# A change to a kernel

A Trainium2 kernel in raw Bass. Each change is traced through the code before it is run; then its result is given, and at the end why.

## The inputs

From the reference program:

~~~python
kernel_name = 'mk_conv_seq_d2_conv_nhwc256_4ca787'
~~~

The reference program's inputs, by name, type and shape:

~~~text
x: float32 [4, 64, 256, 256]
L0_conv_z: float32 [1, 256, 33]
L0_conv_Xw1: float32 [33, 64]
L0_conv_Xb1: float32 [64]
L0_conv_Xw2: float32 [64, 64]
L0_conv_Xb2: float32 [64]
L0_conv_Xw3: float32 [64, 64]
L0_conv_Xb3: float32 [64]
L0_conv_Xwo: float32 [64, 64]
L0_conv_Xfreq: float32 [1, 64]
L0_conv_Yw1: float32 [33, 64]
L0_conv_Yb1: float32 [64]
L0_conv_Yw2: float32 [64, 64]
L0_conv_Yb2: float32 [64]
L0_conv_Yw3: float32 [64, 64]
L0_conv_Yb3: float32 [64]
L0_conv_Ywo: float32 [64, 64]
L0_conv_Yfreq: float32 [1, 64]
L0_conv_bias: float32 [64]
L1_conv_weights: float32 [64, 256, 256]
L1_conv_gamma: float32 [64]
L1_conv_beta: float32 [64]
~~~

## The kernel

This version passes the check below.

~~~python
import math
from contextlib import ExitStack
import concourse.bass as bass
import numpy as np
from concourse import mybir
F32 = mybir.dt.float32
F32R = mybir.dt.float32r
ALU = mybir.AluOpType
ACT = mybir.ActivationFunctionType
P = 128
BLOCKS = 2
SIDE = P * BLOCKS
EMB = 33
ORDER = 64
PAD = P + SIDE
BN_EPS = 1e-5
COL_W2, COL_W3, COL_WO = 0, P, 2 * P
COL_BIAS, COL_FREQ = 3 * P, 3 * P + 3
COL_DECAY = 3 * P + 4
COL_CHAN = COL_DECAY + SIDE
ROUND_MAGIC = 1.5 * 2.0 ** 23
TWO_PI_BELOW = float(np.nextafter(np.float32(2.0 * math.pi), np.float32(0.0)))
UNROLL = 8
LOAD_AHEAD = 4
LAG_W, LAG_U, LAG_Z, LAG_RED = 2, 2, 3, 4
LAG_MEAN, LAG_VAR, LAG_NORM = 6, 7, 8
LAG_LOAD_W, LAG_LOAD_X, LAG_STORE = 2, 3, LOAD_AHEAD + LAG_NORM + 1
class Step:
    def __init__(self, body, place):
        self.body, self.place = body, place
    def static(self):
        return isinstance(self.body, int)
    def number(self, offset=0):
        return self.body * UNROLL + (self.place + offset)
    def channel(self, offset=0):
        return self.body * (UNROLL // 2) + (self.place // 2 + offset)
    def trail(self, lag):
        return Step(self.body, self.place - lag)
    def first_of_channel(self):
        return self.place % 2 == 0
    def half(self):
        return self.place % 2
    def slot(self, n):
        return self.place % n
    def ring(self, n):
        return self.place // 2 % n
    def turn(self, n):
        return self.body * (UNROLL // (2 * n)) + (self.place // 2 // n + 1)
def run_steps(engine, pairs, fill, last_lag, stage):
    for s in range(fill):
        stage(Step(s // UNROLL, s % UNROLL))
    with engine.Fori(fill // UNROLL, pairs // UNROLL) as body:
        for place in range(UNROLL):
            stage(Step(body, place))
    for s in range(pairs, pairs + last_lag + 1):
        stage(Step(s // UNROLL, s % UNROLL))
def build(nc, x, xt, wt, zt, w1, params, out):
    CH, IMGS = xt.shape[0], xt.shape[2]
    PAIR = IMGS // 2
    PAIRS = CH * 2
    assert IMGS == 4 and PAIRS % UNROLL == 0
    GROUPS = IMGS * BLOCKS
    XR = 4
    NPARAM = params.shape[1]
    def active(st):
        return not st.static() or 0 <= st.number() < PAIRS
    def starts(st):
        return st.first_of_channel() and active(st)
    def wait(eng, sem, st, offset):
        if not st.static() or st.number(offset) > 0:
            eng.wait_ge(sem, st.number(offset))
    def wait_chan(eng, sem, st, offset):
        if not st.static() or st.channel(offset) > 0:
            eng.wait_ge(sem, st.channel(offset))
    with ExitStack() as ctx:
        def sb(name, shape, dt=F32):
            return ctx.enter_context(nc.sbuf_tensor(name, shape, dt))
        def ps(name, shape):
            return ctx.enter_context(nc.psum_tensor(name, shape, F32))
        def sem(name):
            return ctx.enter_context(nc.semaphore(name))
        pad_dram = nc.dram_tensor("filters_padded", [CH, 5, PAD], F32, kind="Internal")
        par = sb("par", [P, NPARAM])
        zt_sb = sb("zt_sb", [EMB, SIDE])
        w1_sb = sb("w1_sb", [EMB, P])
        arg = sb("arg", [P, SIDE])
        turns = sb("turns", [P, SIDE])
        hid = sb("hid", [P, SIDE])
        part = sb("part", [P, SIDE])
        freq_turns = sb("freq_turns", [P, 1])
        filt = sb("filt", [P, 3, PAD])
        ones = sb("ones", [P, P])
        minus_half = sb("minus_half", [P, 1])
        xt_sb = sb("xt_sb", [P, XR, IMGS, BLOCKS, SIDE])
        x_sb = sb("x_sb", [P, 2, 2, BLOCKS, PAIR, SIDE])
        xh = sb("xh", [P, 4, PAIR, BLOCKS, SIDE], F32R)
        xl = sb("xl", [P, 4, PAIR, BLOCKS, SIDE], F32R)
        toep = sb("toep", [P, XR, 2, 2, SIDE], F32R)
        toep_whole = sb("toep_whole", [P, XR, P])
        uh = sb("uh", [P, 2, BLOCKS, PAIR, SIDE], F32R)
        ul = sb("ul", [P, 2, BLOCKS, PAIR, SIDE], F32R)
        z_sb = sb("z_sb", [P, XR, 2, BLOCKS, PAIR, SIDE])
        zh = sb("zh", [P, 2, BLOCKS, PAIR, SIDE], F32R)
        zl = sb("zl", [P, 2, BLOCKS, PAIR, SIDE], F32R)
        w_sb = sb("w_sb", [P, 2, BLOCKS, SIDE])
        wh = sb("wh", [P, 2, BLOCKS, SIDE], F32R)
        wl = sb("wl", [P, 2, BLOCKS, SIDE], F32R)
        products = sb("products", [P, 2, BLOCKS, PAIR, SIDE], mybir.dt.bfloat16)
        red = sb("red", [P, XR, GROUPS])
        stat = sb("stat", [P, XR, GROUPS, 6])
        mv = sb("mv", [P, XR, 2])
        dev = sb("dev", [P, XR, 1])
        spread = sb("spread", [P, XR, 1])
        mean = sb("mean", [P, XR, 1])
        veps = sb("veps", [P, XR, 1])
        rstd = sb("rstd", [P, XR, 1])
        gain = sb("gain", [P, XR, 1])
        spacer = sb("spacer", [P, 1])
        centred = sb("centred", [P, XR, GROUPS])
        shift0 = sb("shift0", [P, XR, GROUPS])
        shift = sb("shift", [P, XR, GROUPS])
        ps_u = ps("ps_u", [P, BLOCKS, PAIR, SIDE])
        ps_z = ps("ps_z", [P, BLOCKS, PAIR, SIDE])
        ps_c = ps("ps_c", [P, BLOCKS, PAIR, SIDE])
        ps_mean = ps("ps_mean", [P, 512])
        ps_var = ps("ps_var", [P, 512])
        params_landed = sem("params_landed")
        const_ready = sem("const_ready")
        layer_done = sem("layer_done")
        reduced = sem("reduced")
        hid_ready = sem("hid_ready")
        filt_ready = sem("filt_ready")
        filt_stored = sem("filt_stored")
        xt_landed = [sem(f"xt_landed{i}") for i in range(XR)]
        x_landed = [sem(f"x_landed{i}") for i in range(2)]
        t_landed = [sem(f"t_landed{i}") for i in range(XR)]
        w_landed = [sem(f"w_landed{i}") for i in range(2)]
        xh_ready = sem("xh_ready")
        xl_ready = sem("xl_ready")
        wh_ready = sem("wh_ready")
        wl_ready = sem("wl_ready")
        u_done = sem("u_done")
        uh_ready = sem("uh_ready")
        ul_ready = sem("ul_ready")
        y_done = sem("y_done")
        z_ready = sem("z_ready")
        zh_ready = sem("zh_ready")
        zl_ready = sem("zl_ready")
        c_done = sem("c_done")
        bn_ready = sem("bn_ready")
        red_ready = sem("red_ready")
        shifted = sem("shifted")
        mv_ready = sem("mv_ready")
        mean_done = sem("mean_done")
        dev_ready = sem("dev_ready")
        spread_ready = sem("spread_ready")
        var_done = sem("var_done")
        veps_ready = sem("veps_ready")
        rstd_ready = sem("rstd_ready")
        gain_ready = sem("gain_ready")
        centred_ready = sem("centred_ready")
        shift0_ready = sem("shift0_ready")
        shift_ready = sem("shift_ready")
        norm_done = sem("norm_done")
        stored = [[sem(f"stored{i}_{h}") for h in range(2)] for i in range(XR)]
        def chan_value(kind, st):
            return par[:, bass.ds(st.channel(COL_CHAN + kind * CH), 1)]
        block = ctx.enter_context(nc.Block())
        @block.sync
        def _(sp):
            sp.dma_start(zt_sb[:, :], zt).then_inc(params_landed, 16)
            sp.dma_start(w1_sb[:, :], w1).then_inc(params_landed, 16)
            sp.dma_start(par[:, :], params).then_inc(params_landed, 16)
            def load_xt(m, slot):
                sp.dma_start(xt_sb[:, slot, :, :, :].rearrange("p b k h -> p (b k h)"),
                             xt[m, :, :, :, :].rearrange("p b k h -> p (b k h)"))\
                    .then_inc(xt_landed[slot], 16)
            def load_x(m, slot):
                sp.dma_start(x_sb[:, slot, :, :, :, :].rearrange("p c k b w -> p (c k b w)"),
                             x[m, :, :, :, :, :].rearrange("p c k b w -> p (c k b w)"))\
                    .then_inc(x_landed[slot], 16)
            def load_w(m, slot):
                sp.dma_start(w_sb[:, slot, :, :].rearrange("p k w -> p (k w)"),
                             wt[m, :, :, :].rearrange("p k w -> p (k w)"))\
                    .then_inc(w_landed[slot], 16)
            def load_toeplitz(m, slot):
                src = bass.AP(pad_dram, m * (5 * PAD) + 1, [[1, P], [PAD, 4], [1, SIDE]])
                sp.dma_start(toep[:, slot, :, :, :].bitcast(F32).rearrange("p f q a -> p (f q) a"), src)\
                    .then_inc(t_landed[slot], 16)
                src = bass.AP(pad_dram, m * (5 * PAD) + (4 * PAD + 1), [[1, P], [1, P]])
                sp.dma_start(toep_whole[:, slot, :], src).then_inc(t_landed[slot], 16)
            load_xt(0, 0)
            load_w(0, 0)
            load_xt(1, 1)
            sp.wait_ge(filt_ready, 3)
            for f in range(2):
                sp.dma_start(pad_dram[:, 2 * f:2 + 3 * f, :].rearrange("c q n -> c (q n)"),
                             filt[f * CH:(f + 1) * CH, 0:2 + f, :].rearrange("c q n -> c (q n)"))\
                    .then_inc(filt_stored, 16)
            sp.wait_ge(filt_stored, 32)
            def stage(st):
                done = st.trail(LAG_STORE)
                if active(done):
                    m, slot, h = done.channel(), done.ring(XR), done.half()
                    wait(sp, norm_done, done, 1)
                    sp.dma_start(out[m, :, h, :, :, :].rearrange("p k b w -> p (k b w)"),
                                 z_sb[:, slot, h, :, :, :].rearrange("p k b w -> p (k b w)"))\
                        .then_inc(stored[slot][h], 16)
                if starts(st):
                    m, slot = st.channel(), st.ring(XR)
                    wait(sp, y_done, st, -2 * XR + 2)
                    load_toeplitz(m, slot)
                    if not (st.static() and m < 2):
                        load_xt(m, slot)
                ws = st.trail(LAG_LOAD_W)
                if starts(ws) and not (ws.static() and ws.channel() < 1):
                    wait_chan(sp, wl_ready, ws, -1)
                    load_w(ws.channel(), ws.ring(2))
                xs = st.trail(LAG_LOAD_X)
                if starts(xs):
                    wait(sp, z_ready, xs, -2)
                    load_x(xs.channel(), xs.ring(2))
            run_steps(sp, PAIRS, 2 * UNROLL, LAG_STORE, stage)
            for i in range(XR):
                for h in range(2):
                    sp.wait_ge(stored[i][h], 16 * (CH // XR))
        @block.gpsimd
        def _(pool):
            nc.gpsimd.memset(filt[:, :, 0:P], 0.0).then_inc(const_ready, 1)
            nc.gpsimd.memset(ones[:, :], 1.0 / P).then_inc(const_ready, 1)
            nc.gpsimd.memset(minus_half[:, :], -0.5).then_inc(const_ready, 1)
            pool.wait_ge(const_ready, 3)
            def stage(st):
                co = st.trail(LAG_NORM)
                if starts(co):
                    r = co.ring(XR)
                    wait_chan(pool, veps_ready, co, 1)
                    nc.gpsimd.tensor_tensor(rstd[:, r], veps[:, r], minus_half[:, :], ALU.pow)\
                        .then_inc(rstd_ready, 1)
                    wait_chan(pool, rstd_ready, co, 1)
                    nc.gpsimd.tensor_tensor(gain[:, r], rstd[:, r], chan_value(1, co), ALU.mult)\
                        .then_inc(gain_ready, 1)
                    wait_chan(pool, dev_ready, co, 1)
                    nc.gpsimd.tensor_tensor(centred[:, r], red[:, r],
                                            mean[:, r].broadcast_to([P, GROUPS]), ALU.subtract)\
                        .then_inc(centred_ready, 1)
                    wait_chan(pool, gain_ready, co, 1)
                    wait_chan(pool, centred_ready, co, 1)
                    nc.gpsimd.tensor_tensor(shift0[:, r], centred[:, r],
                                            gain[:, r].broadcast_to([P, GROUPS]), ALU.mult)\
                        .then_inc(shift0_ready, 1)
                    wait_chan(pool, shift0_ready, co, 1)
                    nc.gpsimd.tensor_tensor(shift[:, r], shift0[:, r],
                                            chan_value(2, co).broadcast_to([P, GROUPS]), ALU.add)\
                        .then_inc(shift_ready, 1)
                if active(st):
                    wait(pool, xh_ready, st, 1)
                    r, h = st.ring(XR), st.half()
                    nc.gpsimd.tensor_tensor(xl[:, st.slot(4)], xt_sb[:, r, PAIR * h:PAIR * (h + 1)],
                                            xh[:, st.slot(4)].bitcast(F32), ALU.subtract)\
                        .then_inc(xl_ready, 1)
                ws = st.trail(LAG_W)
                if starts(ws):
                    r = ws.ring(2)
                    wait_chan(pool, wh_ready, ws, 1)
                    nc.gpsimd.tensor_tensor(wl[:, r], w_sb[:, r], wh[:, r].bitcast(F32),
                                            ALU.subtract).then_inc(wl_ready, 1)
                zs = st.trail(LAG_Z)
                if active(zs):
                    wait(pool, zh_ready, zs, 1)
                    r, h = zs.ring(XR), zs.half()
                    nc.gpsimd.tensor_tensor(zl[:, zs.slot(2)], z_sb[:, r, h],
                                            zh[:, zs.slot(2)].bitcast(F32), ALU.subtract)\
                        .then_inc(zl_ready, 1)
            run_steps(pool, PAIRS, UNROLL, LAG_NORM + 1, stage)
        @block.scalar
        def _(act):
            for layer in range(3):
                act.wait_ge(reduced, 3 * layer + 4)
                nc.scalar.activation(hid[:, :], part[:, :], ACT.Sin, scale=TWO_PI_BELOW)\
                    .then_inc(hid_ready, 1)
            def stage(st):
                if active(st):
                    r, h = st.ring(XR), st.half()
                    if h == 0:
                        act.wait_ge(xt_landed[r], st.turn(XR) * 16)
                    wait(act, u_done, st, -3)
                    nc.scalar.activation(xh[:, st.slot(4)], xt_sb[:, r, PAIR * h:PAIR * (h + 1)],
                                         ACT.Copy).then_inc(xh_ready, 1)
                ws = st.trail(LAG_W)
                if starts(ws):
                    r = ws.ring(2)
                    act.wait_ge(w_landed[r], ws.turn(2) * 16)
                    wait(act, c_done, ws, -2)
                    nc.scalar.activation(wh[:, r], w_sb[:, r], ACT.Copy).then_inc(wh_ready, 1)
                us = st.trail(LAG_U)
                if active(us):
                    wait(act, u_done, us, 1)
                    wait(act, y_done, us, -1)
                    nc.scalar.activation(uh[:, us.slot(2)], ps_u[:, :, :, :], ACT.Copy)\
                        .then_inc(uh_ready, 1)
                no = st.trail(LAG_NORM)
                if active(no):
                    if no.first_of_channel():
                        wait_chan(act, shift_ready, no, 1)
                    r, h = no.ring(XR), no.half()
                    for k in range(BLOCKS):
                        for b in range(PAIR):
                            g = (h * BLOCKS + k) * PAIR + b
                            last = nc.scalar.activation(z_sb[:, r, h, k, b], z_sb[:, r, h, k, b], ACT.Identity,
                                                        bias=shift[:, r, g:g + 1], scale=gain[:, r])
                    last.then_inc(norm_done, 1)
                zs = st.trail(LAG_Z)
                if active(zs):
                    wait(act, z_ready, zs, 1)
                    wait(act, c_done, zs, -1)
                    r, h = zs.ring(XR), zs.half()
                    nc.scalar.activation(zh[:, zs.slot(2)], z_sb[:, r, h],
                                         ACT.Copy).then_inc(zh_ready, 1)
            run_steps(act, PAIRS, UNROLL, LAG_NORM, stage)
        @block.tensor
        def _(pe):
            def mm(o, a, b, start, stop):
                return nc.tensor.matmul(o, a, b, start=start, stop=stop)
            pe.wait_ge(params_landed, 48)
            mm(ps_u[:, 0, 0, :], w1_sb[:, :], zt_sb[:, :], True, True).then_inc(layer_done, 1)
            for layer, col in enumerate((COL_W2, COL_W3, COL_WO)):
                pe.wait_ge(hid_ready, layer + 1)
                mm(ps_u[:, 0, 0, :], par[:, col:col + P], hid[:, :], True, True).then_inc(layer_done, 1)
            pe.wait_ge(filt_ready, 1)
            pe.wait_ge(const_ready, 3)
            def stage(st):
                us = st.trail(LAG_U)
                if active(us):
                    r = us.ring(XR)
                    if us.first_of_channel():
                        pe.wait_ge(t_landed[r], us.turn(XR) * 32)
                    wait(pe, xl_ready, us, 1)
                    wait(pe, ul_ready, us, 0)
                    s = us.slot(4)
                    for h in range(BLOCKS):
                        rows = slice(P * h, P * (h + 1))
                        for b in range(PAIR):
                            o = ps_u[:, h, b, :]
                            mm(o, xh[:, s, b, 0, rows], toep[:, r, 1, 0, :], True, False)
                            mm(o, xh[:, s, b, 0, rows], toep[:, r, 1, 1, :], False, False)
                            mm(o, xl[:, s, b, 0, rows], toep[:, r, 1, 0, :], False, False)
                            last = mm(o[:, P:SIDE], xt_sb[:, r, PAIR * us.half() + b, 1, rows],
                                      toep_whole[:, r, :], False, True)
                    last.then_inc(u_done, 1)
                zs = st.trail(LAG_Z)
                if active(zs):
                    wait(pe, ul_ready, zs, 1)
                    wait(pe, z_ready, zs, 0)
                    s, r = zs.slot(2), zs.ring(XR)
                    for a in range(BLOCKS):
                        for h in range(a + 1):
                            cols = slice(P * (a - h), P * (a - h + 1))
                            t_h, t_l = toep[:, r, 0, 0, cols], toep[:, r, 0, 1, cols]
                            mm(ps_z[:, a], t_h, uh[:, s, h], h == 0, False)
                            mm(ps_z[:, a], t_h, ul[:, s, h], False, False)
                            last = mm(ps_z[:, a], t_l, uh[:, s, h], False, h == a)
                    last.then_inc(y_done, 1)
                cs = st.trail(LAG_RED)
                if active(cs):
                    wait_chan(pe, wl_ready, cs, 1)
                    wait(pe, zl_ready, cs, 1)
                    wait(pe, red_ready, cs, 0)
                    s, w = cs.slot(2), cs.ring(2)
                    for a in range(BLOCKS):
                        for k in range(BLOCKS):
                            w_h, w_l = wh[:, w, k, P * a:P * (a + 1)], wl[:, w, k, P * a:P * (a + 1)]
                            mm(ps_c[:, a], w_h, zh[:, s, k], k == 0, False)
                            mm(ps_c[:, a], w_h, zl[:, s, k], False, False)
                            last = mm(ps_c[:, a], w_l, zh[:, s, k], False, k == BLOCKS - 1)
                    last.then_inc(c_done, 1)
                ms = st.trail(LAG_MEAN)
                if starts(ms):
                    wait_chan(pe, mv_ready, ms, 1)
                    mm(ps_mean[:, 0:1], ones[:, :], mv[:, ms.ring(XR), 0:1], True, True).then_inc(mean_done, 1)
                vs = st.trail(LAG_VAR)
                if starts(vs):
                    wait_chan(pe, spread_ready, vs, 1)
                    mm(ps_var[:, 0:1], ones[:, :], spread[:, vs.ring(XR)], True, True).then_inc(var_done, 1)
            run_steps(pe, PAIRS, UNROLL, LAG_VAR, stage)
        @block.vector
        def _(dve):
            dve.wait_ge(params_landed, 48)
            nc.vector.tensor_scalar(freq_turns[:, :], par[:, COL_FREQ:COL_FREQ + 1], 1.0 / (2.0 * math.pi),
                                    None, ALU.mult).then_inc(reduced, 1)
            for layer in range(3):
                dve.wait_ge(layer_done, layer + 1)
                dve.wait_ge(reduced, 3 * layer + 1)
                nc.vector.tensor_scalar(arg[:, :], ps_u[:, 0, 0, :],
                                        par[:, COL_BIAS + layer:COL_BIAS + layer + 1],
                                        freq_turns[:, 0:1], ALU.add, ALU.mult).then_inc(reduced, 1)
                dve.wait_ge(reduced, 3 * layer + 2)
                nc.vector.tensor_scalar(turns[:, :], arg[:, :], ROUND_MAGIC, ROUND_MAGIC,
                                        ALU.add, ALU.subtract).then_inc(reduced, 1)
                dve.wait_ge(reduced, 3 * layer + 3)
                if layer > 0:
                    dve.wait_ge(hid_ready, layer)
                nc.vector.tensor_tensor(part[:, :], arg[:, :], turns[:, :], ALU.subtract)\
                    .then_inc(reduced, 1)
            dve.wait_ge(layer_done, 4)
            dve.wait_ge(const_ready, 1)
            nc.vector.tensor_tensor(filt[:, 2, P:PAD], ps_u[:, 0, 0, :], par[:, COL_DECAY:COL_DECAY + SIDE],
                                    ALU.mult).then_inc(filt_ready, 1)
            dve.wait_ge(filt_ready, 1)
            nc.vector.tensor_copy(filt[:, 0, P:PAD].bitcast(F32R), filt[:, 2, P:PAD]).then_inc(filt_ready, 1)
            dve.wait_ge(filt_ready, 2)
            nc.vector.tensor_tensor(filt[:, 1, P:PAD].bitcast(F32R), filt[:, 2, P:PAD], filt[:, 0, P:PAD],
                                    ALU.subtract).then_inc(filt_ready, 1)
            def stage(st):
                co = st.trail(LAG_NORM)
                if starts(co):
                    wait_chan(dve, var_done, co, 1)
                    nc.vector.tensor_scalar(veps[:, co.ring(XR)], ps_var[:, 0:1], BN_EPS, None, ALU.add)\
                        .then_inc(veps_ready, 1)
                vs = st.trail(LAG_VAR)
                if starts(vs):
                    r = vs.ring(XR)
                    wait_chan(dve, mean_done, vs, 1)
                    nc.vector.tensor_scalar(dev[:, r], mv[:, r, 0:1], ps_mean[:, 0:1], None, ALU.subtract)
                    nc.vector.tensor_copy(mean[:, r], ps_mean[:, 0:1]).then_inc(dev_ready, 1)
                    wait_chan(dve, dev_ready, vs, 1)
                    nc.vector.scalar_tensor_tensor(out=spread[:, r], in0=dev[:, r], scalar=dev[:, r],
                                                   in1=mv[:, r, 1:2], op0=ALU.mult, op1=ALU.add)\
                        .then_inc(spread_ready, 1)
                ms = st.trail(LAG_MEAN)
                if starts(ms):
                    r = ms.ring(XR)
                    wait(dve, red_ready, ms, 2)
                    wait(dve, bn_ready, ms, 2)
                    means = stat[:, r].rearrange("p g (h s) -> p g h s", h=2)[:, :, :, 1]
                    nc.vector.tensor_tensor(
                        means, means,
                        red[:, r].unsqueeze(2).broadcast_to([P, GROUPS, 2]),
                        ALU.add).then_inc(shifted, 1)
                    wait_chan(dve, shifted, ms, 1)
                    nc.vector.memset(spacer[:, :], 0.0)
                    nc.vector.bn_aggr(mv[:, r], stat[:, r].rearrange("p g s -> p (g s)"))\
                        .then_inc(mv_ready, 1)
                us = st.trail(LAG_U)
                if active(us):
                    wait(dve, uh_ready, us, 1)
                    nc.vector.tensor_tensor(ul[:, us.slot(2)], ps_u[:, :, :, :],
                                            uh[:, us.slot(2)].bitcast(F32), ALU.subtract)\
                        .then_inc(ul_ready, 1)
                zs = st.trail(LAG_Z)
                if active(zs):
                    r, h = zs.ring(XR), zs.half()
                    if h == 0:
                        dve.wait_ge(x_landed[zs.ring(2)], zs.turn(2) * 16)
                    if not zs.static() or zs.turn(XR) > 1:
                        dve.wait_ge(stored[r][h], (zs.turn(XR) - 1) * 16)
                    wait(dve, y_done, zs, 1)
                    nc.vector.scalar_tensor_tensor(
                        out=z_sb[:, r, h].rearrange("p k b w -> p (k b w)"),
                        in0=x_sb[:, zs.ring(2), h].rearrange("p k b w -> p (k b w)"),
                        scalar=chan_value(0, zs), in1=ps_z[:, :, :, :].rearrange("p k b w -> p (k b w)"),
                        op0=ALU.mult, op1=ALU.add).then_inc(z_ready, 1)
                cs = st.trail(LAG_RED)
                if active(cs):
                    r, h = cs.ring(XR), cs.half()
                    wait(dve, c_done, cs, 1)
                    for k in range(BLOCKS):
                        for b in range(PAIR):
                            g = (h * BLOCKS + k) * PAIR + b
                            last = nc.vector.tensor_tensor_reduce(
                                products[:, cs.slot(2), k, b], z_sb[:, r, h, k, b], ps_c[:, k, b],
                                1.0 / math.sqrt(SIDE), 0.0, ALU.mult, ALU.add, red[:, r, g:g + 1])
                    last.then_inc(red_ready, 1)
                if active(zs):
                    wait(dve, z_ready, zs, 1)
                    r, h = zs.ring(XR), zs.half()
                    for k in range(BLOCKS):
                        for b in range(PAIR):
                            last = nc.vector.bn_stats(stat[:, r, (h * BLOCKS + k) * PAIR + b],
                                                      z_sb[:, r, h, k, b])
                    last.then_inc(bn_ready, 1)
            run_steps(dve, PAIRS, 2 * UNROLL, LAG_NORM, stage)
def decay_rows(channels):
    t = np.linspace(0.0, 1.0, SIDE).astype(np.float32)
    deltas = np.linspace(math.log(0.01) / 1.5, math.log(0.01) / 0.3, channels).astype(np.float32)
    decay = np.exp((-t[None, :] * np.abs(deltas)[:, None]).astype(np.float32))
    return np.concatenate([decay, decay / np.float32(2 * SIDE)]).astype(np.float32)
def kernel(**inputs):
    import concourse.bacc as bacc
    from concourse.bass_utils import run_bass_kernel_spmd
    a = {k: np.asarray(v) for k, v in inputs.items()}
    x = a["x"]
    imgs, ch = x.shape[:2]
    x_in = np.ascontiguousarray(
        x.reshape(2, imgs // 2, ch, BLOCKS, P, SIDE).transpose(2, 4, 0, 3, 1, 5))
    xt_in = np.ascontiguousarray(
        x.reshape(imgs, ch, BLOCKS, P, BLOCKS, P)[:, :, :, ::-1, :, ::-1].transpose(1, 5, 0, 4, 2, 3)
    ).reshape(ch, P, imgs, BLOCKS, SIDE)
    wt_in = np.ascontiguousarray(
        a["L1_conv_weights"].reshape(ch, SIDE, BLOCKS, P).transpose(0, 3, 2, 1))
    zt_in = np.ascontiguousarray(a["L0_conv_z"][0].T)
    w1_in = np.concatenate([a["L0_conv_Xw1"], a["L0_conv_Yw1"]], axis=1)
    params = np.zeros((P, COL_CHAN + 3 * ch), np.float32)
    for col, name in ((COL_W2, "w2"), (COL_W3, "w3"), (COL_WO, "wo")):
        params[0:ORDER, col:col + ORDER] = a["L0_conv_X" + name]
        params[ORDER:P, col + ORDER:col + P] = a["L0_conv_Y" + name]
    for i, name in enumerate(("b1", "b2", "b3", "freq")):
        params[0:ORDER, COL_BIAS + i] = a["L0_conv_X" + name].reshape(-1)
        params[ORDER:P, COL_BIAS + i] = a["L0_conv_Y" + name].reshape(-1)
    params[:, COL_DECAY:COL_DECAY + SIDE] = decay_rows(ch)
    for i, name in enumerate(("L0_conv_bias", "L1_conv_gamma", "L1_conv_beta")):
        params[:, COL_CHAN + i * ch:COL_CHAN + (i + 1) * ch] = a[name][None, :]
    arrays = {"x_in": x_in, "xt_in": xt_in, "wt_in": wt_in, "zt_in": zt_in, "w1_in": w1_in, "params_in": params}
    nc = bacc.Bacc("TRN2", target_bir_lowering=False, num_devices=1)
    args = [nc.dram_tensor(n, v.shape, mybir.dt.from_np(v.dtype), kind="ExternalInput").ap()
            for n, v in arrays.items()]
    out = nc.dram_tensor("out", x_in.shape, F32, kind="ExternalOutput").ap()
    build(nc, *args, out)
    r = run_bass_kernel_spmd(nc, [arrays], core_ids=[0])
    y = r.results[0]["out"]
    return np.ascontiguousarray(y.transpose(2, 4, 0, 3, 1, 5)).reshape(x.shape)
~~~

## The check

Each version is built for the chip and then run in the instruction-level simulator with its race detector on. The run must end, and the outputs must be finite and agree with the reference within bounds. A version can fail by a data race, a semaphore race, a deadlock, NaN or inf, wrong values, a read of memory that it has not written, or a refusal by the build. The simulator fills memory that was never written with NaN and refuses most reads of bytes that still belong to an earlier tile.

## Change 1, to the kernel above

~~~diff
--- before.py
+++ after.py
@@ -23,7 +23,8 @@
 UNROLL = 8
 LOAD_AHEAD = 4
 LAG_W, LAG_U, LAG_Z, LAG_RED = 2, 2, 3, 4
-LAG_MEAN, LAG_VAR, LAG_NORM = 6, 7, 8
+LAG_MEAN = 6
+LAG_SPREAD, LAG_NORM = 7, 9
 LAG_LOAD_W, LAG_LOAD_X, LAG_STORE = 2, 3, LOAD_AHEAD + LAG_NORM + 1
 class Step:
     def __init__(self, body, place):
@@ -110,7 +111,7 @@
         stat = sb("stat", [P, XR, GROUPS, 6])
         mv = sb("mv", [P, XR, 2])
         dev = sb("dev", [P, XR, 1])
-        spread = sb("spread", [P, XR, 1])
+        to_average = sb("to_average", [P, XR, 2])
         mean = sb("mean", [P, XR, 1])
         veps = sb("veps", [P, XR, 1])
         rstd = sb("rstd", [P, XR, 1])
@@ -122,8 +123,7 @@
         ps_u = ps("ps_u", [P, BLOCKS, PAIR, SIDE])
         ps_z = ps("ps_z", [P, BLOCKS, PAIR, SIDE])
         ps_c = ps("ps_c", [P, BLOCKS, PAIR, SIDE])
-        ps_mean = ps("ps_mean", [P, 512])
-        ps_var = ps("ps_var", [P, 512])
+        ps_avg = ps("ps_avg", [P, 2])
         params_landed = sem("params_landed")
         const_ready = sem("const_ready")
         layer_done = sem("layer_done")
@@ -151,10 +151,11 @@
         red_ready = sem("red_ready")
         shifted = sem("shifted")
         mv_ready = sem("mv_ready")
-        mean_done = sem("mean_done")
+        averaged = sem("averaged")
+        mean_in = sem("mean_in")
+        mean_ready = sem("mean_ready")
         dev_ready = sem("dev_ready")
         spread_ready = sem("spread_ready")
-        var_done = sem("var_done")
         veps_ready = sem("veps_ready")
         rstd_ready = sem("rstd_ready")
         gain_ready = sem("gain_ready")
@@ -229,7 +230,8 @@
             nc.gpsimd.memset(filt[:, :, 0:P], 0.0).then_inc(const_ready, 1)
             nc.gpsimd.memset(ones[:, :], 1.0 / P).then_inc(const_ready, 1)
             nc.gpsimd.memset(minus_half[:, :], -0.5).then_inc(const_ready, 1)
-            pool.wait_ge(const_ready, 3)
+            nc.gpsimd.memset(to_average[:, :, :], 0.0).then_inc(const_ready, 1)
+            pool.wait_ge(const_ready, 4)
             def stage(st):
                 co = st.trail(LAG_NORM)
                 if starts(co):
@@ -240,7 +242,7 @@
                     wait_chan(pool, rstd_ready, co, 1)
                     nc.gpsimd.tensor_tensor(gain[:, r], rstd[:, r], chan_value(1, co), ALU.mult)\
                         .then_inc(gain_ready, 1)
-                    wait_chan(pool, dev_ready, co, 1)
+                    wait_chan(pool, mean_ready, co, 1)
                     nc.gpsimd.tensor_tensor(centred[:, r], red[:, r],
                                             mean[:, r].broadcast_to([P, GROUPS]), ALU.subtract)\
                         .then_inc(centred_ready, 1)
@@ -328,7 +330,7 @@
                 pe.wait_ge(hid_ready, layer + 1)
                 mm(ps_u[:, 0, 0, :], par[:, col:col + P], hid[:, :], True, True).then_inc(layer_done, 1)
             pe.wait_ge(filt_ready, 1)
-            pe.wait_ge(const_ready, 3)
+            pe.wait_ge(const_ready, 4)
             def stage(st):
                 us = st.trail(LAG_U)
                 if active(us):
@@ -375,14 +377,17 @@
                             last = mm(ps_c[:, a], w_l, zh[:, s, k], False, k == BLOCKS - 1)
                     last.then_inc(c_done, 1)
                 ms = st.trail(LAG_MEAN)
-                if starts(ms):
-                    wait_chan(pe, mv_ready, ms, 1)
-                    mm(ps_mean[:, 0:1], ones[:, :], mv[:, ms.ring(XR), 0:1], True, True).then_inc(mean_done, 1)
-                vs = st.trail(LAG_VAR)
-                if starts(vs):
-                    wait_chan(pe, spread_ready, vs, 1)
-                    mm(ps_var[:, 0:1], ones[:, :], spread[:, vs.ring(XR)], True, True).then_inc(var_done, 1)
-            run_steps(pe, PAIRS, UNROLL, LAG_VAR, stage)
+                if ms.first_of_channel() and (not ms.static() or 0 <= ms.channel() <= CH):
+                    if ms.static() and ms.channel() == CH:
+                        pe.wait_ge(spread_ready, CH)
+                    else:
+                        wait_chan(pe, mean_in, ms, 1)
+                        wait_chan(pe, spread_ready, ms, 0)
+                    wait_chan(pe, mean_ready, ms, 0)
+                    wait_chan(pe, veps_ready, ms, -1)
+                    mm(ps_avg[:, 0:2], ones[:, :], to_average[:, ms.ring(XR)], True, True)\
+                        .then_inc(averaged, 1)
+            run_steps(pe, PAIRS, UNROLL, LAG_MEAN + 2, stage)
         @block.vector
         def _(dve):
             dve.wait_ge(params_landed, 48)
@@ -403,7 +408,7 @@
                 nc.vector.tensor_tensor(part[:, :], arg[:, :], turns[:, :], ALU.subtract)\
                     .then_inc(reduced, 1)
             dve.wait_ge(layer_done, 4)
-            dve.wait_ge(const_ready, 1)
+            dve.wait_ge(const_ready, 4)
             nc.vector.tensor_tensor(filt[:, 2, P:PAD], ps_u[:, 0, 0, :], par[:, COL_DECAY:COL_DECAY + SIDE],
                                     ALU.mult).then_inc(filt_ready, 1)
             dve.wait_ge(filt_ready, 1)
@@ -414,19 +419,21 @@
             def stage(st):
                 co = st.trail(LAG_NORM)
                 if starts(co):
-                    wait_chan(dve, var_done, co, 1)
-                    nc.vector.tensor_scalar(veps[:, co.ring(XR)], ps_var[:, 0:1], BN_EPS, None, ALU.add)\
+                    wait_chan(dve, averaged, co, 2)
+                    nc.vector.tensor_scalar(veps[:, co.ring(XR)], ps_avg[:, 1:2], BN_EPS, None, ALU.add)\
                         .then_inc(veps_ready, 1)
-                vs = st.trail(LAG_VAR)
+                vs = st.trail(LAG_SPREAD)
                 if starts(vs):
                     r = vs.ring(XR)
-                    wait_chan(dve, mean_done, vs, 1)
-                    nc.vector.tensor_scalar(dev[:, r], mv[:, r, 0:1], ps_mean[:, 0:1], None, ALU.subtract)
-                    nc.vector.tensor_copy(mean[:, r], ps_mean[:, 0:1]).then_inc(dev_ready, 1)
+                    wait_chan(dve, averaged, vs, 1)
+                    nc.vector.tensor_copy(mean[:, r], ps_avg[:, 0:1]).then_inc(mean_ready, 1)
+                    wait_chan(dve, mean_ready, vs, 1)
+                    nc.vector.tensor_scalar(dev[:, r], mv[:, r, 0:1], mean[:, r], None, ALU.subtract)\
+                        .then_inc(dev_ready, 1)
                     wait_chan(dve, dev_ready, vs, 1)
-                    nc.vector.scalar_tensor_tensor(out=spread[:, r], in0=dev[:, r], scalar=dev[:, r],
-                                                   in1=mv[:, r, 1:2], op0=ALU.mult, op1=ALU.add)\
-                        .then_inc(spread_ready, 1)
+                    nc.vector.scalar_tensor_tensor(out=to_average[:, (r + 1) % XR, 1:2], in0=dev[:, r],
+                                                   scalar=dev[:, r], in1=mv[:, r, 1:2], op0=ALU.mult,
+                                                   op1=ALU.add).then_inc(spread_ready, 1)
                 ms = st.trail(LAG_MEAN)
                 if starts(ms):
                     r = ms.ring(XR)
@@ -441,6 +448,8 @@
                     nc.vector.memset(spacer[:, :], 0.0)
                     nc.vector.bn_aggr(mv[:, r], stat[:, r].rearrange("p g s -> p (g s)"))\
                         .then_inc(mv_ready, 1)
+                    wait_chan(dve, mv_ready, ms, 1)
+                    nc.vector.tensor_copy(to_average[:, r, 0:1], mv[:, r, 0:1]).then_inc(mean_in, 1)
                 us = st.trail(LAG_U)
                 if active(us):
                     wait(dve, uh_ready, us, 1)
~~~

### Trace

1. The diff, in order.
 - Constants: `LAG_VAR` goes, `LAG_SPREAD` is 7, `LAG_NORM` goes from 8 to 9, and so `LAG_STORE` from 13 to 14.
 - SBUF: `spread` becomes `to_average` [P, 4, 2]. PSUM: `ps_mean` and `ps_var` become `ps_avg` [P, 2].
 - Semaphores: `averaged`, `mean_in`, `mean_ready` are new; `mean_done`, `var_done` go.
 - Pool: a fourth memset on `const_ready`; `centred` waits `mean_ready`.
 - PE: one matmul per channel 0..CH into `ps_avg`; tail length `LAG_MEAN + 2`.
 - DVE: `veps` reads column 1, `mean` is copied first, `dev` uses `mean`, the spread goes to slot `(r + 1) % XR`, and a copy fills column 0.

2. PSUM space. `ps_u`, `ps_z` and `ps_c` take 2*2*256*4 = 4096 bytes each, six banks from 0 to 12287. `ps_avg` starts bank 6 and is alone there. Its matmul has fp32 operands, with 2 columns in `to_average`, and its output is in PSUM. This place closes.

3. First write of `to_average`. Matmul 0 reads slot 0, both columns. Column 1 comes only from the Pool memset, and `pe.wait_ge(const_ready, 4)` covers it. DVE writes follow `dve.wait_ge(const_ready, 4)`. Column 0 of channel 0 is covered by `mean_in` >= 1. No unwritten byte is read here.

4. Does matmul m+1 overwrite `ps_avg` before its readers finish? It waits `mean_ready` >= m+1, so mean m is copied, and `veps_ready` >= m, so variance m-1 is read. For m+1 = 1 the values are 1 and 0; for m+1 = 5 they are 5 and 4. At CH the branch waits `spread_ready` >= CH, `mean_ready` >= CH, `veps_ready` >= CH-1. The readers wait `averaged` >= m+1 (mean) and m+2 (veps). Access to the bank is ordered in both directions.

5. Slots. The spread of channel 3 goes to slot 0 and matmul 4 reads slot 0. The spread of CH-1 also goes to slot 0, since CH is a multiple of 4, and matmul CH reads slot 0 with an old finite mean in column 0. Slot reuse by channel m follows the DVE wait `averaged` >= m, well after matmul m-4. Same-engine chains `mean` to `dev` to spread each carry a wait, as the Trainium skill's VectorE page demands for a read after a write.

6. Does the statistics chain deadlock? For channel m the DVE fills column 0 in stage 2m+6, writes the spread in 2m+7 and waits for matmul m+1 in stage 2m+9. PE issues matmul m+1 at the end of stage 2m+8, needing DVE stage 2m+7 and the start of 2m+8. DVE reaches both first. The PE tail runs to s = PAIRS+8, and matmul CH sits at PAIRS+6. No cycle.

7. Store ring. DVE stage 2m+11 rewrites the slot of number 2m after its store, issued in sync stage 2m+14. Before it, sync stage 2m+13 needs `z_ready` >= 2m+8, from DVE stage 2m+10, and stage 2m+12 needs `y_done` >= 2m+6. All come earlier, so the longer lag fits.

8. Now the fill of each `run_steps` against the new lag. `active` returns `not st.static() or ...`, so inside `Fori` every stage counts as active, and the fill must cover the largest lag.
 - Sync: fill 16, lag 14. First loop number is 2. Good.
 - DVE: fill 16, lag 9. Good.
 - PE: fill 8, lag 6. Good.
 - Pool: fill 8, lag 9. Body 1, place 0 gives place -9, and -9 % 2 = 1, so `starts(co)` is false. Place 1 gives -8, number 0. Parity saves it.
 - Scalar: `run_steps(act, PAIRS, UNROLL, LAG_NORM, stage)`, fill 8, lag 9, and the guard is `if active(no)`, without the parity test.

9. The scalar case by hand. In the first loop trip, body 1, place 0: `no` = Step(1, -9), number 8-9 = -1. The body is a register value, so `active(no)` is true. `first_of_channel()` is false, so the wait on `shift_ready` is skipped. `ring(4)` is -5 % 4 = 3 and `half()` is 1. Four activations run in place on `z_sb[:, 3, 1, k, b]` with `bias=shift[:, 3, g:g+1]` and `scale=gain[:, 3]`, g = 4..7. With lag 8 that place gave number 0, so this is new.

10. Who has written those bytes? `gain` and `shift` slot 3 come from Pool for channel 3, at Pool stage 2*3+9 = 15. `z_sb[:, 3, 1]` comes first from DVE for number 7, in DVE stage 10.
 Could DVE stage 10 have run already? It waits `uh_ready` for number 8, which the scalar queue produces in stage 10, after this point. Could Pool stage 15 have run? Its `xl` waits for `xh` in much earlier stages come first and depend on scalar stages not reached. So all three operands are unwritten on every schedule, and the simulator holds NaN there.

11. What follows it. DVE overwrites `z_sb[:, 3, 1]` later, ordered by that `uh_ready` wait, so this NaN need not survive. But `last.then_inc(norm_done, 1)` has counted once too often. The store of number 0 waits `norm_done` >= 1, which the phantom trip satisfies; from then on each store may start before its own normalisation ends, a DMA read against a ScalarE write. That race comes later, at sync stage 14 onward.

12. Weighing. The averaging rewrite itself is ordered. The first fault met is the scalar engine's phantom number -1 in scalar stage 8, reading `z_sb`, `shift` and `gain` slot 3 before any write, certain on every schedule. Its report may be worded as NaN on the way, and the premature store is a race behind it. The forecast is a read of never-written memory.

Verdict before the run: it reads memory that it has not written, or goes out of bounds (chance of passing: 3 in 100).

### Result

The version read memory that it had not written, or went out of bounds.

~~~text
RuntimeError: Attempt to read data for sbuf tensor z_sb (id: 25) accessed memory that's uninitialized
~~~

## Trying a fix

Steps 8 and 9 found this. The message's uninitialized `z_sb` is the in-place activation operand of phantom number -1, at slot 3, half 1: scalar fill 8 is shorter than `LAG_NORM` = 9. The fill must cover the lag, as `2 * UNROLL` does, which also removes the extra `norm_done` count. Pool's parity test needs no edit.

~~~diff
--- before.py
+++ after.py
@@ -320,5 +320,5 @@
                     nc.scalar.activation(zh[:, zs.slot(2)], z_sb[:, r, h],
                                          ACT.Copy).then_inc(zh_ready, 1)
-            run_steps(act, PAIRS, UNROLL, LAG_NORM, stage)
+            run_steps(act, PAIRS, 2 * UNROLL, LAG_NORM, stage)
         @block.tensor
         def _(pe):
~~~

Stages 0 to 15 become static, so `active(no)` rejects number -1, and the first loop trip normalises number 7. `norm_done` then counts real numbers only. The vector and sync queues already begin `Fori` at 2, so the trip count is no new demand. The remaining risk is a fault in the averaging exchange that the early read hid; the waits on `mean_ready`, `veps_ready` and `averaged` order both columns, so a pass is likely. Chance of passing: 91 in 100.

The patched version passed the check.

The pass confirms that a static prologue of 16 scalar stages removes the early read; the patched version was not run on a chip. The patch cures the fault, gives up no overlap and keeps the averaging rewrite, at the price of eight more unrolled scalar stages. The Pool queue still fills 8 against a lag of 9 and relies on its parity test; the same longer fill there would end that reliance.

## Why change 1 failed

The rule comes from `run_steps` and `active`: where that guard stands alone, the static fill must be at least the largest lag that it guards, since a register body always counts as active. Before the change, the fill and the scalar lag were equal, so the first loop trip began exactly at a real number. The phantom values are overwritten later, but the surplus `norm_done` lets odd-numbered stores start while their own ScalarE writes are unfinished. A chip could thus store wrong data (not run).

The trace in hindsight. The forecast was right; steps 8, 9 and 10 hold and decide the case.

Step 11 is too wide: "each store may start before its own normalisation ends". Store 2m follows sync stage 2m+13's `z_ready` >= 2m+8, hence DVE stage 2m+10 and the scalar `uh` of number 2m+8, which the strict ScalarE queue puts after norm 2m. Odd stores lack this cover, as do even ones once `x` loads end. The patched version lacks this fault, since its surplus increment is gone.

The pass also settles for the simulator the doubts on `ps_avg`, the slots and the store ring.

To carry over. When a software pipeline's lag constant grows, compare it with the static fill of every engine that uses it: a dynamic loop whose guard treats every trip as active runs a negative step if the fill is shorter, unless a parity test happens to reject it.
